# A change to a kernel

A Trainium2 kernel in raw Bass. Each change is traced through the code before it is run; then its result is given, and at the end why.

## The inputs

From the reference program:

~~~python
kernel_name = 'mk_seq_postln_d1_jaxref_r8_c61703'
_drawn_inputs = setup_inputs
def setup_inputs(seed: int=0):
    np.random.seed(seed)
    _w = jnp.asarray
    def _L0_attn_setup():
        import jax, jax.numpy as jnp
        import numpy as np
        D_MODEL = 256
        N_HEADS = 16
        HEAD_DIM = D_MODEL // N_HEADS
        ROPE_THETA = 10000.0
        BATCH = 2
        SEQ_LEN = 256
        def _apply_rope(x):
            S = x.shape[2]
            inv_freq = 1.0 / ROPE_THETA ** (jnp.arange(0, HEAD_DIM, 2, dtype=jnp.float32) / HEAD_DIM)
            t = jnp.arange(S, dtype=jnp.float32)
            freqs = jnp.outer(t, inv_freq)
            cos = jnp.cos(freqs)
            sin = jnp.sin(freqs)
            x1 = x[..., 0::2]
            x2 = x[..., 1::2]
            rot = jnp.stack([x1 * cos - x2 * sin, x1 * sin + x2 * cos], axis=-1)
            return rot.reshape(x.shape)
        key = jax.random.key(seed)
        ks = jax.random.split(key, 5)
        scale = 1.0 / np.sqrt(D_MODEL)
        x = jax.random.normal(ks[0], (BATCH, SEQ_LEN, D_MODEL), dtype=jnp.float32)
        Wq = jax.random.normal(ks[1], (D_MODEL, D_MODEL), dtype=jnp.float32) * scale
        Wk = jax.random.normal(ks[2], (D_MODEL, D_MODEL), dtype=jnp.float32) * scale
        Wv = jax.random.normal(ks[3], (D_MODEL, D_MODEL), dtype=jnp.float32) * scale
        Wo = jax.random.normal(ks[4], (D_MODEL, D_MODEL), dtype=jnp.float32) * scale
        return {'x': x, 'Wq': Wq, 'Wk': Wk, 'Wv': Wv, 'Wo': Wo}
    _L0_attn_in = _L0_attn_setup()
    def _L0_ffn_setup():
        import jax, jax.numpy as jnp
        import numpy as np
        def _sparsify_2to4(h):
            B, S, I = h.shape
            g = h.reshape(B, S, I // 4, 4)
            a = jnp.abs(g)
            _, idx = jax.lax.top_k(a, 2)
            pos = jnp.arange(4)
            mask = (pos == idx[..., 0:1]) | (pos == idx[..., 1:2])
            return (g * mask.astype(g.dtype)).reshape(B, S, I)
        key = jax.random.key(seed)
        k1, k2, k3, k4 = jax.random.split(key, 4)
        B, S, H, I = (4, 256, 256, 1024)
        x = jax.random.normal(k1, (B, S, H), dtype=jnp.float32)
        w_gate = jax.random.normal(k2, (H, I), dtype=jnp.float32) / np.sqrt(H)
        w_up = jax.random.normal(k3, (H, I), dtype=jnp.float32) / np.sqrt(H)
        w_down = jax.random.normal(k4, (I, H), dtype=jnp.float32) / np.sqrt(I)
        return {'x': x, 'w_gate': w_gate, 'w_up': w_up, 'w_down': w_down}
    _L0_ffn_in = _L0_ffn_setup()
    _d = {'L0_attn_x': _L0_attn_in['x'], 'L0_attn_Wq': _L0_attn_in['Wq'], 'L0_attn_Wk': _L0_attn_in['Wk'], 'L0_attn_Wv': _L0_attn_in['Wv'], 'L0_attn_Wo': _L0_attn_in['Wo'], 'L0_ffn_w_gate': _L0_ffn_in['w_gate'], 'L0_ffn_w_up': _L0_ffn_in['w_up'], 'L0_ffn_w_down': _L0_ffn_in['w_down']}
    _x0 = _d['L0_attn_x']
    _d['L0_attn_x'] = jax.random.normal(jax.random.fold_in(jax.random.key(seed), 1), (8, 512, 256), dtype=_x0.dtype)
    del _x0
    return _d
def setup_inputs(seed=0):
    import zlib
    import numpy as np
    out = dict(_drawn_inputs(seed))
    spreads = {}
    factors = {}
    for name, (base, spread) in spreads.items():
        noise = np.random.default_rng([zlib.crc32(name.encode()), seed]).standard_normal(out[name].shape)
        drawn = base * np.exp(spread * noise) if base else spread * noise
        out[name] = jnp.asarray(drawn.astype(out[name].dtype))
    for name, factor in factors.items():
        out[name] = (out[name] * factor).astype(out[name].dtype)
    return out
~~~

## The kernel

This version passes the check below. Parts that the changes do not touch are left out, as marked.

~~~python
from contextlib import ExitStack
import concourse.bass as bass
from concourse import mybir
f32 = mybir.dt.float32
f32r = mybir.dt.float32r
bf16 = mybir.dt.bfloat16
ALU = mybir.AluOpType
ACT = mybir.ActivationFunctionType
AX = mybir.AxisListType
P = 128
B, S, D = 8, 512, 256
H, DH = 16, 16
I = 1024
NT = S // P
NC = D // P
HH = H // 2
EPS = 1e-5
NEG = -1e30
G4 = 4
NG = H // G4
ROWS = 64
ROWS_MAX = 3 * DH
ROWS_EXP = 3 * DH + 2
SLOTS = 20
STEPS = 20
FILLS = 20
Q3, Q02, Q1 = range(3)
FILL_KIND = [(0, Q3), (0, Q02), (1, Q3), (1, Q02), (0, Q1)]
FILL_AT = -25
# ... lines 30 to 64 stand in the diff
        for op, b, i in misc_at(g):
            bank = BANK[op, i]
            n[bank] += 1
            uses[op, b, i] = n[bank]
    return uses
USES = bank_uses()
# ... lines 71 to 74 left out
class Shared:
    def __init__(self, nc, ctx):
        def sb(name, shape, dt=f32):
            return ctx.enter_context(nc.sbuf_tensor(name, shape, dt))
        def stack(pair):
            flat = pair[:].rearrange("p l c k q -> p (l c k q)")
            return flat.rearrange("p (hh n) -> p hh n", n=S)
# ... lines 82 to 85 left out
        self.ident = sb("ident", [P, P])
        self.y_sb = sb("y_sb", [P, NT, D])
        self.x1_out = ctx.enter_context(nc.semaphore("x1_out"))
        self.gate, self.up = [sb(n, [P, 2, NC, NK, P], f32r) for n in ("w_gate_parts", "w_up_parts")]
        self.q_st0, self.k_st0 = stack(self.gate), stack(self.up)
# ... lines 91 to 102 left out
def attention_phase(nc, x, xT, wqkvT, woT, cos, sin, ffn_weights, q_parts, k_parts, x1, shared):
    ctx = ExitStack()
    with ctx:
        def sb(name, shape, dt=f32):
            return ctx.enter_context(nc.sbuf_tensor(name, shape, dt))
        def sem(name):
            return ctx.enter_context(nc.semaphore(name))
# ... lines 110 to 115 left out
        ident = shared.ident
        ident_b = sb("ident_b", [P, P], bf16)
        mask_b = sb("mask_b", [P, 2, P], bf16)
        mhalf = sb("mhalf", [P, NT])
# ... lines 120 to 132 left out
        nmax = sb("nmax", [P, H, NT])
        nmax_h = sb("nmax_h", [P, H, NT], f32r)
        nmax2 = sb("nmax2", [P, NT, 2 * H])
        nmaxT = sb("nmaxT", [2 * H, S], f32r)
        prob0 = sb("prob0", [P, G4, S])
        prob13 = sb("prob13", [P, G4, S])
        prob2 = sb("prob2", [P, G4, 2 * P])
        oT_sb = sb("oT_sb", [P, NG, S])
        rden = sb("rden", [P, NT, H, 1])
        attn = sb("attn", [P, NT, D])
        aT_h = sb("aT_h", [P, NC, S], f32r)
        aT_l = sb("aT_l", [P, NC, S], f32r)
        y_sb = shared.y_sb
        stats = sb("stats", [P, NT, 6])
# ... lines 147 to 152 stand in the diff
        mi_ps = [ctx.enter_context(nc.psum_tensor(f"mi_ps{i}", [P, S], f32)) for i in range(3)]
        w_in = sem("w_in")
        w_high = sem("w_high")
        w_low = sem("w_low")
# ... lines 157 to 163 left out
        x_in = sem("x_in")
        x_split = sem("x_split")
        mi_full = [sem(f"mi_full{i}") for i in range(3)]
        mi_ev = [sem(f"mi_ev{i}") for i in range(3)]
# ... lines 168 to 174 stand in the diff
        nm_dma = sem("nm_dma")
        ex_done = sem("ex_done")
        ex_act = sem("ex_act")
        masked = sem("masked")
        pv_done = sem("pv_done")
        oT_ev = sem("oT_ev")
        rden_s = sem("rden_s")
        aT_hs = sem("aT_hs")
        stat = sem("stat")
        mv = sem("mv")
        rs = sem("rs")
# ... lines 186 to 198 stand in the diff
        def rope_op(engine, nc_engine, b, n):
            t, k = n // 3, n % 3
            raw = qk_raw[:, t % 2, :].rearrange("p (a h d) -> p a h d", a=2, h=H)
            rot = qk_rot[:, t, :]
            if k == 0:
                wait_evacuated(engine, "QK", b, t)
                if t == 0 and b > 0:
                    wait_made(engine, "T", b - 1, 3)
                nc_engine.tensor_tensor(rot.rearrange("p (a h d) -> p a h d", a=2, h=H), raw,
                                        cos_sb[:, t, :, None, :].broadcast_to([P, 2, H, DH]),
                                        ALU.mult).then_inc(rope, 1)
            elif k == 1:
                if not (b == 0 and t == 0):
                    engine.wait_ge(rope, 3 * NT * b + n - 1)
                nc_engine.tensor_tensor(rope_s[:].rearrange("p (a h d) -> p a h d", a=2, h=H), raw,
                                        sin_sb[:, t, :, None, :].broadcast_to([P, 2, H, DH]),
                                        ALU.mult).then_inc(rope, 1)
            else:
                engine.wait_ge(rope, 3 * NT * b + n)
                nc_engine.tensor_tensor(rot.rearrange("p (n e) -> p n e", e=2),
                                        rot.rearrange("p (n e) -> p n e", e=2),
                                        rope_s[:].rearrange("p (n e) -> p n e", e=2)[:, :, ::-1],
                                        ALU.add).then_inc(rope, 1)
        block = ctx.enter_context(nc.Block())
        @block.sync
        def _(sp):
            sp.dma_start(xT_sb[:], xT[0].rearrange("(c p) n -> p c n", p=P)).then_inc(xT_in, 16)
            wqkv = wqkvT.rearrange("(c p) n -> p c n", p=P)
            sp.dma_start(raw_qk, wqkv[:, :, 0:S]).then_inc(w_in, 16)
            sp.dma_start(raw_v, wqkv[:, :, S:]).then_inc(w_in, 16)
            sp.dma_start(raw_o, woT.rearrange("(c p) n -> p c n", p=P)).then_inc(w_in, 16)
            for dst, src in ((cos_sb, cos), (sin_sb, sin)):
                sp.dma_start(dst[:], src.rearrange("(t p) a d -> p t a d", p=P)).then_inc(w_in, 16)
            sp.wait_ge(ones_s, 1)
            for par in range(2):
                for hp in range(2):
                    lo = ROWS * hp + ROWS_MAX
                    sp.dma_start(k_st[par][lo:lo + 2].bitcast(f32),
                                 ones[:, None, :].broadcast_to([2, HH, S])).then_inc(ones_in, 16)
            def load_xT(b):
                sp.wait_ge(x_split, 2 * b)
                sp.dma_start(xT_sb[:], xT[b].rearrange("(c p) n -> p c n", p=P)).then_inc(xT_in, 16)
# ... lines 241 to 265 stand in the diff
                    sp.wait_ge(ex_done, STEPS * (b - 1))
                for hp in range(2):
                    for e in range(2):
                        row, at = HH * (2 * hp + e), ROWS * hp + ROWS_MAX + e
                        sp.dma_start(q_st[b % 2][at:at + 1].bitcast(f32),
                                     nmaxT[row:row + HH].bitcast(f32)).then_inc(nm_dma, 16)
            def load_x(b):
                if b > 0:
                    sp.wait_ge(x1_out, 16 * b)
                sp.dma_start(y_sb[:], x[b].rearrange("(t p) d -> p t d", p=P)).then_inc(x_in, 16)
            def store_x1(b):
                sp.wait_ge(ln, NT * (b + 1))
                sp.dma_start(x1[b].rearrange("(t p) d -> p t d", p=P), y_sb[:]).then_inc(x1_out, 16)
            def load_ffn_weights():
                sp.wait_ge(pv_done, PV_PER * (B - 1))
                for dst, src in zip(shared.raw_weights(), ffn_weights):
                    sp.dma_start(dst, src).then_inc(shared.weights_in, 16)
# ... lines 283 to 302 stand in the diff
        @block.gpsimd
        def _(pool):
            nc.gpsimd.memset(ident[:], 0.0).then_inc(const_s, 1)
            nc.gpsimd.memset(mask_b[:], 0.0).then_inc(const_s, 1)
            nc.gpsimd.memset(mhalf[:], -0.5).then_inc(const_s, 1)
            pool.wait_ge(const_s, 3)
            nc.gpsimd.affine_select(out=ident[:], in_=ident[:], compare_op=ALU.not_equal, fill=1.0, base=0,
# ... lines 310 to 313 left out
            nc.gpsimd.tensor_copy(ident_b[:], ident[:]).then_inc(idb_s, 1)
            for i in range(2):
                nc.gpsimd.memset(v_sb[i][:], 1.0).then_inc(v_ones, 1)
# ... lines 317 to 323 stand in the diff
                nc.gpsimd.tensor_tensor(xl[b % 2][:], xT_sb[:], xh[b % 2][:].bitcast(f32),
                                        ALU.subtract).then_inc(x_split, 1)
            def keep_causal(block, n):
                nc.gpsimd.affine_select(out=block, in_=block, compare_op=ALU.is_ge, fill=0.0, base=0,
                                        pattern=[[0, n], [1, P]], channel_multiplier=-1).then_inc(masked, 1)
            def mask(b, n):
                s = n % 5
                if s in (1, 3, 4):
                    pool.wait_ge(ex_act, STEPS * b + n + 1)
                if s == 1:
                    keep_causal(prob0[:, :, 0:P], G4)
                elif s == 3:
                    keep_causal(prob13[:, :, 0:P], G4)
# ... lines 337 to 357 stand in the diff
            nc.scalar.activation(xh[0][:], xT_sb[:], ACT.Copy).then_inc(x_split, 1)
            act.wait_ge(w_in, 5 * 16)
            nc.scalar.activation(wqkv_h[:, :, 0:S], raw_qk, ACT.Copy).then_inc(w_high, 1)
            nc.scalar.activation(wqkv_h[:, :, S:], raw_v, ACT.Copy).then_inc(w_high, 1)
            nc.scalar.activation(wo_h[:], raw_o, ACT.Copy).then_inc(w_high, 1)
            def ev_qk(b, t):
                wait_made(act, "QK", b, t)
                if NT * b + t >= 2:
                    act.wait_ge(rope, 3 * (NT * b + t - 2) + 2)
                nc.scalar.activation(qk_raw[:, t % 2, :], bank_of("QK", t)[:], ACT.Copy).then_inc(
                    mi_ev[BANK["QK", t]], 1)
            def ev_v(b, t):
# ... lines 370 to 376 stand in the diff
                                     ACT.Copy).then_inc(mi_ev[BANK["V", t]], 1)
            def high_qkT(b, i):
                wait_made(act, "T", b, i)
                if b > 0 and i % 2 == 0:
                    act.wait_ge(spill[i // 2], PER_SPILL * b)
                nc.scalar.activation(part_h[:, i, :], bank_of("T", i)[:], ACT.Copy).then_inc(qkT_h, 1)
            def ev_nm(b):
                wait_made(act, "nm", b, 0)
                if b > 0:
                    act.wait_ge(nm_dma, PER_NM * b)
                nc.scalar.activation(nmaxT[:], bank_of("nm", 0)[0:2 * H, :], ACT.Copy).then_inc(
                    mi_ev[BANK["nm", 0]], 1)
            def high_aT(b, c):
                wait_made(act, "aT", b, c)
                if b > 0:
                    wait_made(act, "Wo", b - 1, 1)
                nc.scalar.activation(aT_h[:, c, :], bank_of("aT", c)[:], ACT.Copy).then_inc(aT_hs, 1)
            def exp_step(b, n):
                j, s = divmod(n, 5)
                act.wait_ge(ex_done, STEPS * b + n + 1)
                before = PV_PER * b + 2 * j
                if before:
                    act.wait_ge(pv_done, before - 1 if s < 2 else before)
                out = (prob0[:, 0:2, :], prob0[:, 2:4, :], prob13[:, 0:2, :], prob13[:, 2:4, :],
                       prob2[:].rearrange("p (hp r) n -> p hp (r n)", hp=2))[s]
                nc.scalar.activation(out, ex_ps[:], ACT.Exp).then_inc(ex_act, 1)
            def ev_oT(b, j):
                act.wait_ge(pv_done, PV_PER * b + 2 * j + 2)
                if j == 0 and b > 0:
# ... lines 406 to 411 stand in the diff
                for op, b, i in misc_at(g):
                    if op == "QK":
                        ev_qk(b, i)
                    elif op == "V":
                        ev_v(b, i)
                    elif op == "T":
                        high_qkT(b, i)
                    elif op == "nm":
                        ev_nm(b)
                    elif op == "aT":
                        high_aT(b, i)
# ... lines 423 to 428 stand in the diff
            nc.vector.memset(bmax[:], NEG).then_inc(bmax_set, 1)
            dve.wait_ge(x_split, 1)
            nc.vector.tensor_tensor(xl[0][:], xT_sb[:], xh[0][:].bitcast(f32), ALU.subtract).then_inc(x_split, 1)
            dve.wait_ge(w_high, 1)
            nc.vector.tensor_tensor(wqkv_l[:, :, 0:S], raw_qk, wqkv_h[:, :, 0:S].bitcast(f32),
                                    ALU.subtract).then_inc(w_low, 1)
            dve.wait_ge(w_high, 2)
            nc.vector.tensor_tensor(wqkv_l[:, :, S:], raw_v, wqkv_h[:, :, S:].bitcast(f32),
                                    ALU.subtract).then_inc(w_low, 1)
            dve.wait_ge(w_high, 3)
            nc.vector.tensor_tensor(wo_l[:], raw_o, wo_h[:].bitcast(f32), ALU.subtract).then_inc(w_low, 1)
            def block_max(b, f):
                j, (pair, kind) = f // 5, FILL_KIND[f % 5]
                dve.wait_ge(mx_done, FILLS * b + f + 1)
                if b == 0 and f == 0:
                    dve.wait_ge(bmax_set, 1)
# ... lines 445 to 456 stand in the diff
                nc.vector.tensor_reduce(out=nmax[:], in_=bmax[:].rearrange("p h (w s) -> p h w s", w=NT),
                                        axis=AX.X, op=ALU.max, negate=True).then_inc(nm, 1)
                dve.wait_ge(nm, 4 * b + 1)
                nc.vector.tensor_copy(nmax_h[:], nmax[:]).then_inc(nm, 1)
                dve.wait_ge(nm, 4 * b + 2)
                if b > 0:
                    wait_made(dve, "nm", b - 1, 0)
                view = nmax2[:].rearrange("p w (hp e hh) -> p e hp hh w", hp=2, e=2)
                src = [a.rearrange("p (hh hp) w -> p hp hh w", hp=2) for a in (nmax[:], nmax_h[:].bitcast(f32))]
                nc.vector.tensor_copy(view[:, 0], src[1]).then_inc(nm, 1)
                nc.vector.tensor_tensor(view[:, 1], src[0], src[1], ALU.subtract).then_inc(nm, 1)
            def low_qkT(b, i):
                dve.wait_ge(qkT_h, NT * b + i + 1)
                if b > 0 and i % 2 == 0:
                    dve.wait_ge(spill[i // 2], PER_SPILL * b)
                nc.vector.tensor_tensor(part_l[:, i, :], bank_of("T", i)[:], part_h[:, i, :].bitcast(f32),
                                        ALU.subtract).then_inc(mi_ev[BANK["T", i]], 1)
            def normalise(b, t):
                o = bank_of("O", t)[:].rearrange("p (h c) -> p h c", h=H)
                wait_made(dve, "O", b, t)
                if t == 0 and b > 0:
                    wait_made(dve, "aT", b - 1, 1)
                nc.vector.reciprocal(rden[:, t], o[:, :, DH:DH + 1]).then_inc(rden_s, 1)
                dve.wait_ge(rden_s, NT * b + t + 1)
                nc.vector.tensor_tensor(attn[:, t, :].rearrange("p (h d) -> p h d", h=H), o[:, :, 0:DH],
                                        rden[:, t].broadcast_to([P, H, DH]), ALU.mult).then_inc(
                                            mi_ev[BANK["O", t]], 1)
            def low_aT(b, c):
                dve.wait_ge(aT_hs, NC * b + c + 1)
                nc.vector.tensor_tensor(aT_l[:, c, :], bank_of("aT", c)[:], aT_h[:, c, :].bitcast(f32),
                                        ALU.subtract).then_inc(mi_ev[BANK["aT", c]], 1)
            def residual(b, u):
                wait_made(dve, "Wo", b, u)
                dve.wait_ge(x_in, 16 * (b + 1))
                y = y_sb[:, 2 * u:2 * u + 2, :]
                nc.vector.tensor_tensor(y, bank_of("Wo", u)[:].rearrange("p (t d) -> p t d", t=2), y,
                                        ALU.add).then_inc(mi_ev[BANK["Wo", u]], 1)
            def statistics(b, u):
                wait_evacuated(dve, "Wo", b, u)
                if b > 0:
                    dve.wait_ge(mv, NT * b)
                for t in (2 * u, 2 * u + 1):
                    nc.vector.bn_stats(stats[:, t, :], y_sb[:, t, :]).then_inc(stat, 1)
            def mean_and_variance(b):
# ... lines 501 to 513 stand in the diff
                for c in range(NC):
                    for a in range(HALVES):
                        views.append([pair[:, part, c, 4 * a:4 * a + 4, :] for part in range(2)] + [v[:, c, a]])
            def split_ffn_weight(n):
                high, low, raw = views[n]
                if n == 0:
                    dve.wait_ge(shared.weights_in, 4 * 16)
                    dve.wait_ge(ex_done, STEPS * (B - 1))
                nc.vector.tensor_copy(high, raw).then_inc(shared.w_parts, 1)
                dve.wait_ge(shared.w_parts, 2 * n + 1)
                nc.vector.tensor_tensor(low, raw, high.bitcast(f32), ALU.subtract).then_inc(shared.w_parts, 1)
            for g in range(G_FROM, G_TO):
                b, f = divmod(g - FILL_AT, SLOTS)
                if 0 <= b < B:
                    block_max(b, f)
# ... lines 529 to 555 stand in the diff
        def _(pe):
            def start_bank(op, b, i):
                before = USES[op, b, i] - 1
                if before:
                    pe.wait_ge(mi_ev[BANK[op, i]], before)
                return bank_of(op, i)
            def three_terms(out, lh, ll, rh, rl):
                terms = [(a, r, c) for c in range(NC) for a, r in ((lh, rh), (lh, rl), (ll, rh))]
                for n, (a, r, c) in enumerate(terms):
                    last = nc.tensor.matmul(out, a(c), r(c), start=n == 0, stop=n == len(terms) - 1)
                return last
            def project_qk(b, t):
                out = start_bank("QK", b, t)
# ... lines 569 to 571 left out
                        pe.wait_ge(w_low, 1)
                tok, par = slice(P * t, P * t + P), b % 2
                three_terms(out[:], lambda c: xh[par][:, c, tok], lambda c: xl[par][:, c, tok],
                            lambda c: wqkv_h[:, c, 0:2 * D], lambda c: wqkv_l[:, c, 0:2 * D]).then_inc(
# ... lines 576 to 582 stand in the diff
                            lambda c: wqkv_h[:, c, 2 * D:], lambda c: wqkv_l[:, c, 2 * D:]).then_inc(
                                mi_full[BANK["V", t]], 1)
            def transpose_qk(b, i):
                out, n = start_bank("T", b, i), T_PART[i]
                if i == 0:
                    pe.wait_ge(rope, 3 * NT * (b + 1))
                for t in range(NT):
                    last = nc.tensor.transpose(out[:, P * t:P * t + P], qk_rot[:, t, P * n:P * n + P], ident[:])
                last.then_inc(mi_full[BANK["T", i]], 1)
            def transpose_maxima(b):
                out = start_bank("nm", b, 0)
                pe.wait_ge(nm, 4 * (b + 1))
                for w, t in enumerate(WTILE):
                    last = nc.tensor.transpose(out[0:2 * H, P * t:P * t + P], nmax2[:, w, :], ident[:])
                last.then_inc(mi_full[BANK["nm", 0]], 1)
            def output_heads(b, t):
                out = start_bank("O", b, t)
                if t == 0:
                    pe.wait_ge(oT_ev, NG * (b + 1))
                for j in range(NG):
                    last = nc.tensor.transpose(out[:, P * j:P * j + P], oT_sb[:, j, P * t:P * t + P], ident[:])
                last.then_inc(mi_full[BANK["O", t]], 1)
            def output_transposes(b, c):
                out = start_bank("aT", b, c)
                if c == 0:
                    for t in range(NT):
                        wait_evacuated(pe, "O", b, t)
                for t in range(NT):
                    last = nc.tensor.transpose(out[:, P * t:P * t + P], attn[:, t, P * c:P * c + P], ident[:])
                last.then_inc(mi_full[BANK["aT", c]], 1)
            def output_product(b, u):
                out = start_bank("Wo", b, u)
                if u == 0:
                    for c in range(NC):
                        wait_evacuated(pe, "aT", b, c)
                    if b == 0:
                        pe.wait_ge(w_low, 3)
                for v in range(2):
                    tok = slice(P * (2 * u + v), P * (2 * u + v) + P)
                    last = three_terms(out[:, D * v:D * v + D], lambda c: aT_h[:, c, tok], lambda c: aT_l[:, c, tok],
                                       lambda c: wo_h[:, c, :], lambda c: wo_l[:, c, :])
# ... lines 624 to 645 stand in the diff
                    return last
                if kind == Q3:
                    last = scores(0, hh, 3)
                elif kind == Q02:
                    scores(0, hh, 0)
                    last = scores(P, hh, 2)
                else:
                    scores(0, 2 * j, 1)
                    last = scores(2 * P, 2 * j + 1, 1)
                last.then_inc(mx_done, 1)
            def score_step(b, n):
                j, s = divmod(n, 5)
                par = b % 2
                if STEPS * b + n:
                    pe.wait_ge(ex_act, STEPS * b + n)
# ... lines 661 to 663 left out
                def scores(at, hh, kt):
                    for hp in range(2):
                        rows = slice(ROWS * hp, ROWS * hp + ROWS_EXP)
                        last = nc.tensor.matmul(ex_ps[:, hp, at:at + S - P * kt],
                                                k_st[par][rows, hh, P * kt:P * kt + P],
                                                q_st[par][rows, hh, P * kt:], start=True, stop=True)
                    return last
                if s < 2:
                    last = scores(0, 2 * j + s, 0)
                elif s < 4:
                    scores(0, 2 * j + s - 2, 1)
                    last = scores(3 * P, 2 * j + s - 2, 3)
                else:
                    scores(0, 2 * j, 2)
                    last = scores(2 * P, 2 * j + 1, 2)
                last.then_inc(ex_done, 1)
            def pv_product(b, j, kt, probs):
                for g in range(G4):
                    last = nc.tensor.matmul(pv_ps[32 * g:32 * g + 32, P * kt:], v_sb[b % 2][:, kt, G4 * j + g, :],
                                            probs(g), start=kt == 0, stop=kt == 2, skip_group_check=True)
                return last
            def pv_first(b, j):
                if j == 0:
                    for t in range(NT):
                        wait_evacuated(pe, "V", b, t)
                if NG * b + j:
                    pe.wait_ge(oT_ev, NG * b + j)
                pe.wait_ge(masked, MASKS * b + 4 * j + 1)
                pv_product(b, j, 0, lambda g: prob0[:, g, :]).then_inc(pv_done, 1)
            def pv_rest(b, j):
                pe.wait_ge(masked, MASKS * b + 4 * j + 4)
# ... lines 695 to 697 left out
            def stay_warm(n):
                pe.wait_ge(mx_read, FILLS * B)
                for _ in range(n):
                    nc.tensor.matmul(mx_ps[:, 0, :], wqkv_h[:, 0, 0:P], wqkv_h[:, 0, 0:S], start=True, stop=True)
            pe.wait_ge(idb_s, 1)
            for g in range(G_FROM, G_TO):
                b, f = divmod(g - FILL_AT, SLOTS)
                if 0 <= b < B:
                    max_scores(b, f)
                if 0 <= g < SLOTS * B:
                    score_step(g // SLOTS, g % SLOTS)
# ... lines 709 to 741 left out
def ffn_phase(nc, x1, out, shared):
    ctx = ExitStack()
    with ctx:
        def sb(name, shape, dt=f32):
            return ctx.enter_context(nc.sbuf_tensor(name, shape, dt))
        def sem(name):
            return ctx.enter_context(nc.semaphore(name))
# ... lines 749 to 752 left out
        ident = shared.ident
        mhalf = sb("mhalf2", [P, NT])
# ... lines 755 to 759 left out
        y_sb = [shared.xT_sb[:].rearrange("p c (t d) -> p (c t) d", d=D), shared.y_sb[:]]
# ... lines 761 to 767 left out
        vare = sb("vare2", [P, NT])
        meanvar = [sb(f"meanvar2_{i}", [P, NT, 2]) for i in range(2)]
        rstd = [sb(f"rstd2_{i}", [P, NT]) for i in range(2)]
        mrstd = [sb(f"mrstd{i}", [P, NT]) for i in range(2)]
# ... lines 772 to 794 left out
        mv = sem("f_mv")
        rs = sem("f_rs")
        ln = sem("f_ln")
# ... lines 798 to 807 left out
        def _(sp):
# ... lines 809 to 835 left out
        def _(pool):
# ... lines 837 to 842 left out
            def layer_norm(b, par):
                wait_apart(pool, spare_pool, mv, NT * (b + 1))
                nc.gpsimd.tensor_scalar(vare[:], meanvar[par][:, :, 1], EPS, None, ALU.add).then_inc(rs, 1)
                pool.wait_ge(rs, LN_STEPS * b + 1)
                nc.gpsimd.tensor_tensor(rstd[par][:], vare[:], mhalf[:], ALU.pow).then_inc(rs, 1)
                pool.wait_ge(rs, LN_STEPS * b + 2)
                nc.gpsimd.tensor_tensor(mrstd[par][:], meanvar[par][:, :, 0], rstd[par][:], ALU.mult).then_inc(rs, 1)
                wait_apart(pool, spare_pool, rs, LN_STEPS * b + 3)
                nc.gpsimd.tensor_scalar(mrstd[par][:], mrstd[par][:], -1.0, None, ALU.mult).then_inc(rs, 1)
# ... lines 852 to 861 left out
        def _(act):
# ... lines 863 to 884 left out
            def apply_norm(b, par):
                act.wait_ge(rs, LN_STEPS * (b + 1))
                for t in range(NT):
                    nc.scalar.activation(y_sb[par][:, t, :], y_sb[par][:, t, :], ACT.Identity, bias=mrstd[par][:, t:t + 1],
                                         scale=rstd[par][:, t:t + 1]).then_inc(ln, 1)
# ... lines 890 to 922 left out
        def _(dve):
# ... lines 924 to 1027 left out
        def _(pe):
            def project(b, k, par):
                first = isinstance(b, int) and b == 0 and k < 2
                if k == 0:
                    pe.wait_ge(xt_l, NC * (b + 1))
                for dst, wh, wl, read, inc in ((g_ps, wg_h, wg_l, silu_s, g_done), (u_ps, wu_h, wu_l, h_s, u_done)):
# ... lines 1034 to 1036 left out
                    for c in range(NC):
                        for w, xx in ((wh, xh), (wh, xl), (wl, xh)):
                            last = nc.tensor.matmul(dst[k % 2][:], w[:, c, k, :], xx[par][:, c, :],
# ... lines 1040 to 1062 left out
            def down(b, t, par):
# ... lines 1064 to 1070 left out
                for k in range(NK):
                    for hm, w in ((hm_h, wd_h), (hm_h, wd_l), (hm_l, wd_h)):
                        last = nc.tensor.matmul(d_ps[t % 2][:, 0:D], hm[par][:, k, tok], w[:, k, :],
# ... lines 1074 to 1076 left out
            def transpose_x(b, c, first=False):
# ... lines 1078 to 1081 left out
                for t in range(NT):
                    last = nc.tensor.transpose(x_bank(b, c)[:, P * t:P * t + P], xr[:, t, P * c:P * c + P], ident[:])
# ... lines 1084 to 1142 left out
~~~

## The check

Each version is built for the chip and then run in the instruction-level simulator with its race detector on. The run must end, and the outputs must be finite and agree with the reference within bounds. A version can fail by a data race, a semaphore race, a deadlock, NaN or inf, wrong values, a read of memory that it has not written, or a refusal by the build. The simulator fills memory that was never written with NaN and refuses most reads of bytes that still belong to an earlier tile. The race detector takes semaphore waits and drains, with what follows from them, as order. Queue order serves between TensorE's matmuls and transposes, except in the row-tile case below; on another engine it does not order a compute instruction's write after an earlier compute instruction's read, whatever the distance. It also counts as data races, when nothing orders them, two engines on one PSUM bank and 32-partition quadrant, reads included; two matmuls from different row tiles of one tiling mode into one bank and quadrant; and two Pool instructions in which different Q7 cores both read or both write the same 16 partitions, the cores being counted from each operand's start partition. A wait on an engine's compute instruction covers its earlier compute instructions. Most reads of SBUF or PSUM bytes last written under another tensor's name are refused, padding included.

## Change 1, to the kernel above

~~~diff
--- before.py
+++ after.py
@@ -30,35 +30,42 @@
 WTILE = [0, 2, 1, 3]
 WIN = 3
 FIRST = {Q3: 9, Q02: 2, Q1: 6}
-MISC = {
-    0: [("QK", 3, -40)],
-    2: [("O", 0, 22), ("O", 1, 22), ("O", 2, 22)],
-    4: [("O", 3, 24), ("T", 0, -36)],
-    5: [("T", 1, -35), ("V", 0, -15)],
-    7: [("T", 2, -33), ("V", 1, -13)],
-    9: [("T", 3, -31), ("V", 2, -11)],
-    10: [("V", 3, -10), ("aT", 0, 30), ("aT", 1, 30)],
-    12: [("Wo", 0, 32)],
-    14: [("Wo", 1, 34)],
-    15: [("QK", 0, -45)],
-    17: [("QK", 1, -43), ("nm", 0, -3)],
-    19: [("QK", 2, -41)],
-}
-BANK = {("QK", 3): 0, ("O", 0): 1, ("O", 1): 2, ("O", 2): 0, ("O", 3): 1, ("T", 0): 2, ("T", 1): 0, ("V", 0): 1,
-        ("T", 2): 2, ("V", 1): 0, ("T", 3): 1, ("V", 2): 2, ("V", 3): 0, ("aT", 0): 1, ("aT", 1): 2, ("Wo", 0): 0,
-        ("Wo", 1): 1, ("QK", 0): 2, ("QK", 1): 0, ("nm", 0): 1, ("QK", 2): 2}
-AT = {(op, i): at for found in MISC.values() for op, i, at in found}
+MISC = [
+    ("Wo", 1, 40), ("V", 0, -18), ("V", 1, -18), ("T", 0, -37), ("V", 2, -16), ("V", 3, -16), ("T", 1, -35),
+    ("O", 0, 25), ("O", 1, 27), ("O", 2, 27), ("O", 3, 28), ("T", 2, -31), ("T", 3, -31), ("QK", 0, -50),
+    ("QK", 1, -48), ("QK", 2, -46), ("QK", 3, -45), ("nm", 0, -4), ("aT", 0, 37), ("aT", 1, 37), ("Wo", 0, 39),
+]
+BANK = {(op, i): n % 3 for n, (op, i, _) in enumerate(MISC)}
 T_PART = [0, 2, 1, 3]
+V_FIRST, V_LAST = 0, 3
 PV_FIRST_AT, PV_REST_AT = 3, 6
-ROPE_AT = [-44, -44, -43, -42, -42, -41, -40, -40, -39, -39, -38, -38]
-SPLIT_AT = [-49, -48]
-G_FROM, G_TO = AT["QK", 0], SLOTS * (B - 1) + 42
+ROPE_AT = [-49, -49, -48, -47, -47, -46, -45, -45, -44, -44, -43, -43]
+SPLIT_AT = [-54, -53]
+QUARTER_AT = [-32, -30, -25, -20]
+QK_1 = [-50, -49, -48, -47]
+T_1 = [-44, -43, -42, -41]
+QUARTER_0 = [-33, -33, -29, -29]
+QUARTER_1 = [-41, -41, -39, -39]
+NM_0, PLACE_0 = -6, -5
+LN_AT = [47, 48]
+G_FROM, G_TO = -50, SLOTS * (B - 1) + 51
 WARM_FROM, WARM, WARM_END = SLOTS * (B - 1), 2, 24
+def slot_of(op, b, i):
+    at = next(at for o, n, at in MISC if (o, n) == (op, i))
+    if b == 0 and op == "nm":
+        at = NM_0
+    if b == 1 and op == "QK":
+        at = QK_1[i]
+    if b == 1 and op == "T":
+        at = T_1[i]
+    return SLOTS * b + at
 def batch_at(g, at):
     b, r = divmod(g - at, SLOTS)
     return b if r == 0 and 0 <= b < B else None
+def batches_of(g, op, i, later=0):
+    return [b for b in range(B) if slot_of(op, b, i) + later == g]
 def misc_at(g):
-    return [(op, batch_at(g, at), i) for op, i, at in MISC.get(g % SLOTS, ()) if batch_at(g, at) is not None]
+    return [(op, b, i) for op, i, _ in MISC for b in batches_of(g, op, i)]
 def bank_uses():
     uses, n = {}, [0] * 3
     for g in range(G_FROM, G_TO):
@@ -147,6 +154,7 @@
         meanvar = sb("meanvar", [P, NT, 2])
         vare = sb("vare", [P, NT])
         rstd = sb("rstd", [P, NT])
+        mrstd = sb("mrstd", [P, NT])
         mx_ps = ctx.enter_context(nc.psum_tensor("mx_ps", [P, 2, S], f32))
         ex_ps = ctx.enter_context(nc.psum_tensor("ex_ps", [P, 2, S], f32))
         pv_ps = ctx.enter_context(nc.psum_tensor("pv_ps", [P, S], f32))
@@ -168,7 +176,7 @@
         rope = sem("rope")
         qkT_h = sem("qkT_h")
         spill = [sem(f"spill{i}") for i in range(2)]
-        stack = [sem(f"stack{i}") for i in range(2)]
+        stack = [sem(f"stack{i}") for i in range(NG)]
         mx_done = sem("mx_done")
         mx_read = sem("mx_read")
         nm = sem("nm")
@@ -186,13 +194,15 @@
         ln = sem("ln")
         x1_out = shared.x1_out
         PER_SPILL, PER_STACK, PER_NM = 4 * 16, 8 * 16, 4 * 16
-        PV_PER, MASKS = 2 * NG, 4 * NG
+        PV_PER, MASKS, LN_PER = 2 * NG, 4 * NG, 4
         def bank_of(op, i):
             return mi_ps[BANK[op, i]]
         def wait_made(engine, op, b, i):
             engine.wait_ge(mi_full[BANK[op, i]], USES[op, b, i])
         def wait_evacuated(engine, op, b, i):
             engine.wait_ge(mi_ev[BANK[op, i]], USES[op, b, i])
+        def fill_banks(b, f):
+            return ex_ps if b == 0 and f % 2 else mx_ps
         raw_qk = prob0[:, 0:NC, :]
         raw_v = prob13[:, 0, :].rearrange("p (c n) -> p c n", c=NC)
         raw_o = prob13[:, 1, :].rearrange("p (c n) -> p c n", c=NC)
@@ -241,25 +251,26 @@
             def spill_part(b, i):
                 n = T_PART[i]
                 if i % 2 == 0 and b >= 2:
-                    sp.wait_ge(stack[i // 2], PER_STACK * (b - 1))
+                    for j in (i, i + 1):
+                        sp.wait_ge(stack[j], PER_STACK * (b - 1))
                 dst = (q_parts, k_parts)[n // 2][b % 2, 8 * (n % 2):8 * (n % 2) + 8]
                 e_h, e_l = ((1, 0), (0, 1))[n // 2]
                 sp.wait_ge(qkT_h, NT * b + i + 1)
                 sp.dma_start(dst[:, DH * e_h:DH * e_h + DH], part_h[:, i, :].bitcast(f32)).then_inc(spill[i // 2], 16)
                 wait_evacuated(sp, "T", b, i)
                 sp.dma_start(dst[:, DH * e_l:DH * e_l + DH], part_l[:, i, :].bitcast(f32)).then_inc(spill[i // 2], 16)
-            def fill_stack(b, half):
-                sp.wait_ge(spill[half], PER_SPILL * (b + 1))
+            def fill_stack(b, j):
+                sp.wait_ge(spill[j // 2], PER_SPILL * (b + 1))
                 if b >= 2:
-                    sp.wait_ge(ex_done, STEPS * (b - 2) + 10 * (half + 1))
-                hh = slice(4 * half, 4 * half + 4)
+                    sp.wait_ge(ex_done, STEPS * (b - 2) + 5 * (j + 1))
+                hh = slice(2 * j, 2 * j + 2)
                 for dst, parts, places in ((q_st[b % 2], q_parts[b % 2], ((0, 0, 2 * DH), (2 * DH, DH, DH))),
                                            (k_st[b % 2], k_parts[b % 2], ((0, 0, DH), (DH, 0, 2 * DH)))):
                     for hp in range(2):
                         src = parts.rearrange("(hh hp) r n -> hp r hh n", hp=2)[hp]
                         for to, at, n in places:
                             lo = ROWS * hp + to
-                            sp.dma_start(dst[lo:lo + n, hh].bitcast(f32), src[at:at + n, hh]).then_inc(stack[half], 16)
+                            sp.dma_start(dst[lo:lo + n, hh].bitcast(f32), src[at:at + n, hh]).then_inc(stack[j], 16)
             def place_maxima(b):
                 wait_evacuated(sp, "nm", b, 0)
                 if b >= 2:
@@ -283,20 +294,24 @@
                 sp.wait_ge(x1_out, 16)
                 sp.dma_start(shared.xr(), x1[0].rearrange("(t p) d -> p t d", p=P)).then_inc(shared.xr_in, 16)
             for g in range(G_FROM, G_TO):
-                if (b := batch_at(g, -2)) is not None:
+                if (b := batch_at(g, -2)) is not None and b > 0:
                     place_maxima(b)
+                if g == PLACE_0:
+                    place_maxima(0)
                 for i in range(4):
-                    if (b := batch_at(g, AT["T", i] + 1)) is not None:
+                    for b in batches_of(g, "T", i, later=1):
                         spill_part(b, i)
-                if (b := batch_at(g, -31)) is not None:
-                    fill_stack(b, 0)
-                if (b := batch_at(g, -20)) is not None:
-                    fill_stack(b, 1)
-                if (b := batch_at(g, -58)) is not None and b > 0:
+                for j in range(NG):
+                    for b in range(B):
+                        if g == SLOTS * b + {0: QUARTER_0, 1: QUARTER_1}.get(b, QUARTER_AT)[j]:
+                            fill_stack(b, j)
+                if (b := batch_at(g, -60)) is not None and b > 1:
                     load_xT(b)
-                if (b := batch_at(g, 22)) is not None:
+                if g == G_FROM + 1:
+                    load_xT(1)
+                if (b := batch_at(g, 30)) is not None:
                     load_x(b)
-                if (b := batch_at(g, 39)) is not None:
+                if (b := batch_at(g, 49)) is not None:
                     store_x1(b)
                 if g == SLOTS * (B - 1) + 2:
                     load_ffn_weights()
@@ -317,7 +332,7 @@
             def split_high(b):
                 pool.wait_ge(xT_in, 16 * (b + 1))
                 if b >= 2:
-                    wait_made(pool, "V", b - 2, 3)
+                    wait_made(pool, "V", b - 2, V_LAST)
                 nc.gpsimd.tensor_scalar(xh[b % 2][:], xT_sb[:], 1.0, None, ALU.mult).then_inc(x_split, 1)
             def split_low(b):
                 pool.wait_ge(x_split, 2 * b + 1)
@@ -337,21 +352,31 @@
                     keep_causal(prob13[:, :, 3 * P:], G4)
                 elif s == 4:
                     keep_causal(prob2[:, :, 0:P], G4)
+            def layer_norm(b):
+                pool.wait_ge(mv, NT * (b + 1))
+                if b > 0:
+                    pool.wait_ge(ln, NT * b)
+                nc.gpsimd.tensor_scalar(vare[:], meanvar[:, :, 1], EPS, None, ALU.add).then_inc(rs, 1)
+                pool.wait_ge(rs, LN_PER * b + 1)
+                nc.gpsimd.tensor_tensor(rstd[:], vare[:], mhalf[:], ALU.pow).then_inc(rs, 1)
+                pool.wait_ge(rs, LN_PER * b + 2)
+                nc.gpsimd.tensor_tensor(mrstd[:], meanvar[:, :, 0], rstd[:], ALU.mult).then_inc(rs, 1)
+                pool.wait_ge(rs, LN_PER * b + 3)
+                nc.gpsimd.tensor_scalar(mrstd[:], mrstd[:], -1.0, None, ALU.mult).then_inc(rs, 1)
+            split_high(1)
+            split_low(1)
             for g in range(G_FROM, G_TO):
-                if (b := batch_at(g, SPLIT_AT[0])) is not None and b > 0:
+                if (b := batch_at(g, SPLIT_AT[0])) is not None and b > 1:
                     split_high(b)
-                if (b := batch_at(g, SPLIT_AT[1])) is not None and b > 0:
+                if (b := batch_at(g, SPLIT_AT[1])) is not None and b > 1:
                     split_low(b)
                 for n, at in enumerate(ROPE_AT):
-                    if (b := batch_at(g, at)) is not None and b > 0:
+                    if (b := batch_at(g, at)) is not None and b > 1:
                         rope_op(pool, nc.gpsimd, b, n)
                 if 0 <= g < SLOTS * B:
                     mask(g // SLOTS, g % SLOTS)
-                if (b := batch_at(g, 37)) is not None:
-                    pool.wait_ge(mv, NT * (b + 1))
-                    nc.gpsimd.tensor_scalar(vare[:], meanvar[:, :, 1], EPS, None, ALU.add).then_inc(rs, 1)
-                    pool.wait_ge(rs, 2 * b + 1)
-                    nc.gpsimd.tensor_tensor(rstd[:], vare[:], mhalf[:], ALU.pow).then_inc(rs, 1)
+                if (b := batch_at(g, 43)) is not None:
+                    layer_norm(b)
         @block.scalar
         def _(act):
             act.wait_ge(xT_in, 16)
@@ -370,7 +395,7 @@
                 wait_made(act, "V", b, t)
                 if b < 2:
                     act.wait_ge(v_ones, b + 1)
-                elif t == 0:
+                elif t == V_FIRST:
                     act.wait_ge(pv_done, PV_PER * (b - 1))
                 nc.scalar.activation(v_sb[b % 2][:, t, :, 0:DH],
                                      bank_of("V", t)[:, 0:D].rearrange("p (h d) -> p h d", h=H),
@@ -406,6 +431,11 @@
                     for t in range(NT):
                         wait_made(act, "O", b - 1, t)
                 nc.scalar.activation(oT_sb[:, j, :], pv_ps[:], ACT.Copy).then_inc(oT_ev, 1)
+            def apply_norm(b, u):
+                act.wait_ge(rs, LN_PER * (b + 1))
+                for t in (2 * u, 2 * u + 1):
+                    nc.scalar.activation(y_sb[:, t, :], y_sb[:, t, :], ACT.Identity, bias=mrstd[:, t:t + 1],
+                                         scale=rstd[:, t:t + 1]).then_inc(ln, 1)
             for g in range(G_FROM, G_TO):
                 if 0 <= g < SLOTS * B:
                     exp_step(g // SLOTS, g % SLOTS)
@@ -423,6 +453,9 @@
                 for j in range(NG):
                     if (b := batch_at(g, 5 * j + PV_REST_AT)) is not None:
                         ev_oT(b, j)
+                for u in range(2):
+                    if (b := batch_at(g, LN_AT[u])) is not None:
+                        apply_norm(b, u)
         @block.vector
         def _(dve):
             nc.vector.memset(ones[:], 1.0).then_inc(ones_s, 1)
@@ -445,12 +478,12 @@
                 at = FIRST[kind]
                 if kind == Q1:
                     out = bmax[:, 4 * j:4 * j + 4, at:at + 2].rearrange("p (r hp) n -> p hp r n", hp=2)
-                    src = mx_ps[:].rearrange("p hp (r n k) -> p hp r n k", r=2, n=2)
+                    src = fill_banks(b, f)[:].rearrange("p hp (r n k) -> p hp r n k", r=2, n=2)
                 else:
                     n = {Q3: 1, Q02: 4}[kind]
                     head = 4 * j + 2 * pair
                     out = bmax[:, head:head + 2, at:at + n]
-                    src = mx_ps[:].rearrange("p hp (n k) -> p hp n k", n=n)
+                    src = fill_banks(b, f)[:].rearrange("p hp (n k) -> p hp n k", n=n)
                 nc.vector.tensor_reduce(out=out, in_=src, axis=AX.X, op=ALU.max).then_inc(mx_read, 1)
             def negate_max(b):
                 dve.wait_ge(mx_read, FILLS * (b + 1))
@@ -501,13 +534,8 @@
                 for t in range(NT):
                     dve.wait_ge(stat, NT * b + t + 1)
                     if b > 0:
-                        dve.wait_ge(ln, NT * b)
+                        dve.wait_ge(rs, LN_PER * b)
                     nc.vector.bn_aggr(meanvar[:, t, :], stats[:, t, :]).then_inc(mv, 1)
-            def apply_norm(b, u):
-                dve.wait_ge(rs, 2 * (b + 1))
-                for t in (2 * u, 2 * u + 1):
-                    nc.vector.tensor_scalar(y_sb[:, t, :], y_sb[:, t, :], meanvar[:, t, 0:1], rstd[:, t:t + 1],
-                                            ALU.subtract, ALU.mult).then_inc(ln, 1)
             views = []
             for pair, raw in zip((shared.gate, shared.up), shared.raw_weights()):
                 v = raw.rearrange("p c (a q j) -> p c a j q", a=HALVES, j=4)
@@ -529,27 +557,25 @@
                 if (b := batch_at(g, -6)) is not None:
                     negate_max(b)
                 for t in range(NT):
-                    if batch_at(g, AT["QK", t]) == 0:
-                        for k in range(3):
-                            rope_op(dve, nc.vector, 0, 3 * t + k)
+                    for b in batches_of(g, "QK", t):
+                        if b < 2:
+                            for k in range(3):
+                                rope_op(dve, nc.vector, b, 3 * t + k)
                 for i in range(4):
-                    if (b := batch_at(g, AT["T", i] + 1)) is not None:
+                    for b in batches_of(g, "T", i, later=1):
                         low_qkT(b, i)
                 for t in range(NT):
-                    if (b := batch_at(g, AT["O", t] + 1)) is not None:
+                    for b in batches_of(g, "O", t, later=1):
                         normalise(b, t)
                 for c in range(NC):
-                    if (b := batch_at(g, AT["aT", c] + 1)) is not None:
+                    for b in batches_of(g, "aT", c, later=1):
                         low_aT(b, c)
                 for u in range(2):
-                    if (b := batch_at(g, AT["Wo", u] + 1)) is not None:
+                    for b in batches_of(g, "Wo", u, later=1):
                         residual(b, u)
                         statistics(b, u)
-                if (b := batch_at(g, 36)) is not None:
+                if (b := batch_at(g, 42)) is not None:
                     mean_and_variance(b)
-                for u in range(2):
-                    if (b := batch_at(g, 38 + u)) is not None:
-                        apply_norm(b, u)
                 if 0 <= g - SLOTS * (B - 1) - 5 < 8:
                     split_ffn_weight(g - SLOTS * (B - 1) - 5)
         @block.tensor
@@ -576,7 +602,7 @@
                                 mi_full[BANK["QK", t]], 1)
             def project_v(b, t):
                 out = start_bank("V", b, t)
-                if b == 0 and t == 0:
+                if b == 0 and t == V_FIRST:
                     pe.wait_ge(w_low, 2)
                 tok, par = slice(P * t, P * t + P), b % 2
                 three_terms(out[:, 0:D], lambda c: xh[par][:, c, tok], lambda c: xl[par][:, c, tok],
@@ -624,22 +650,23 @@
                 last.then_inc(mi_full[BANK["Wo", u]], 1)
             def max_masks(b, f):
                 kind = FILL_KIND[f % 5][1]
-                if FILLS * b + f:
-                    pe.wait_ge(mx_read, FILLS * b + f)
+                before = FILLS * b + f - (1 if b == 0 else 0)
+                if before > 0:
+                    pe.wait_ge(mx_read, before)
                 first, step = {Q3: (3, 1), Q02: (0, 3), Q1: (1, 2)}[kind]
                 for hp in range(2):
-                    diagonals = mx_ps[:, hp, :].rearrange("p (n k) -> p n k", n=NT)[:, first:NT:step, :]
+                    diagonals = fill_banks(b, f)[:, hp, :].rearrange("p (n k) -> p n k", n=NT)[:, first:NT:step, :]
                     nc.tensor.matmul(diagonals, ident_b[:], mask_b[:, 0:1 if kind == Q3 else 2, :], start=True,
                                      stop=False, skip_group_check=True)
             def max_scores(b, f):
                 j, (pair, kind) = f // 5, FILL_KIND[f % 5]
                 hh, par = 2 * j + pair, b % 2
-                if f in (0, 10):
-                    pe.wait_ge(stack[f // 10], PER_STACK * (b + 1))
+                if f % 5 == 0:
+                    pe.wait_ge(stack[f // 5], PER_STACK * (b + 1))
                 def scores(at, hh, qt):
                     for hp in range(2):
                         rows = slice(ROWS * hp, ROWS * hp + ROWS_MAX)
-                        last = nc.tensor.matmul(mx_ps[:, hp, at:at + (qt + 1) * P],
+                        last = nc.tensor.matmul(fill_banks(b, f)[:, hp, at:at + (qt + 1) * P],
                                                 q_st[par][rows, hh, P * qt:P * qt + P],
                                                 k_st[par][rows, hh, 0:(qt + 1) * P], start=False, stop=True,
                                                 skip_group_check=True)
~~~

### Trace

**Step 1. Inventory, in diff order.**
- Tables: `MISC` is a list, `BANK` is `n % 3`, batches 0 and 1 get their own slots, and the loop is g = -50..190.
- `mrstd` adds 16 bytes per partition.
- `stack` goes from 2 semaphores to `NG` = 4.
- `LN_PER = 4`; `fill_banks` sends odd fills of batch 0 to `ex_ps`.
- SP: `spill_part` waits on two stacks, `fill_stack` works by quarters, and `load_xT`, `load_x`, `store_x1` and `place_maxima` move.
- Pool: `V_LAST`, a four-op `layer_norm`, `split_high(1)`/`split_low(1)` up front, rope only for b > 1.
- ACT: `V_FIRST`, and `apply_norm` on `y_sb`.
- DVE: `fill_banks` reads, bn_aggr waits `rs`, rope for batches 0 and 1, new slots.
- PE: `V_FIRST`, `before` in `max_masks`, `stack[f // 5]`.

**Step 2. Bank rotation.** The banks are Wo1 0, V0 1, V1 2, T0 0, V2 1, V3 2, T1 0, O0 1, O1 2, O2 0, O3 1, T2 2, T3 0, QK0-3 1,2,0,1, nm 2, aT 0,1, Wo0 2. `bank_uses` counts in `misc_at` order, and `start_bank` waits `mi_ev` for `USES - 1`. Use k+1 therefore starts only after evacuation k, and neither `mi_full` nor `mi_ev` can be met by the wrong increment.

**Step 3. Can the prologue deadlock?** Batch 1 QK is at g = -30..-27 and T at -24..-21. QK(1,1), bank 2, needs T(0,2) evacuated. DVE does that at -30, after rope(1,0), which needs T(0,3) made (PE, -31) and QK(1,0) evacuated. T(1,1), bank 0, at -23 needs T(1,0) evacuated. DVE does that at -23 after block_max f=2, whose `max_scores` stands before T(1,1) on PE. T(1,3) needs T(1,1), evacuated at -22 in the same manner. `ev_qk(1,2)` needs rope >= 14, supplied by DVE at -30 and -29. There is no cycle. In a middle trip, O2 (phase 7) is evacuated at 8 and T3 takes bank 0 at 9; aT at 17 is evacuated at 18, before Wo0 at 19.

**Step 4. Batch 0 fills in `ex_ps`.** For b=0, `before = f - 1`: f=2 waits 1 read (fill 0, the same tensor), and f=19 waits 18 (fill 17). Could score step 0 overwrite fill 19 unread? `max_masks(1, 0)` waits `mx_read >= 20`. Its call stands in left-out lines, but it must precede the b=1 `max_scores` at g = -5, ahead of g = 0 on PE. That wait protects the bank.

**Step 5. Layer norm.** Pool ops wait `rs` at 4b+1, 4b+2 and 4b+3, and ACT waits 4(b+1). Pool waited `mv`, a DVE increment after the residual and bn_stats, so the ACT write of `y_sb` follows them. Rewriting `rstd`/`mrstd` waits `ln >= 4b`; rewriting `meanvar` waits `rs >= 4b`. `store_x1(b)` at 20b+49 waits `ln`, and `load_x(b+1)` at 20b+50 waits `x1_out`. All operands are SBUF with [P,1] scalars, legal on ScalarE.

**Step 6. Splits and ropes.** `load_xT(1)` waits `x_split >= 2`; Pool waits `xT_in >= 32`, then `x_split >= 3`. Rope(1,0) waits T(0,3) made before rewriting `qk_rot`. These are ordered.

**Step 7. Quarter contents.** A call issues 2 tensors x 2 hp x 2 places = 8 DMAs, 128 counts, equal to `PER_STACK`. Quarter j holds hh 2j and 2j+1, and fills 5j..5j+4 read those. For b >= 2, `sp.wait_ge(ex_done, STEPS * (b - 2) + 5 * (j + 1))` covers the old readers. Parts T0/T1 hold hh 0-3, hence the waits on stacks 0 and 1.

**Step 8. Are stack increments of successive batches kept apart?** PE waits `stack[j] >= 128(b+1)` at f = 5j. If batch b+1's DMAs can be in flight before batch b's have all landed and been waited for, their increments can meet that wait.
For b >= 2, `fill_stack(b, j)` waits for score step 5j+4 of batch b-2, at PE slot 20(b-2)+5j+4. The batch b-1 stack wait is at PE slot 20(b-2)+5j-5, earlier. That wait has passed, so the steady state is clean.

**Step 9. Batch 1 has no `ex_done` wait.** SP issues `fill_stack(0,1)` at g = -33 and `fill_stack(1,1)` at 20-41 = -21. The latter's only wait is `spill[0] >= 128`, which depends on T(1,0) and T(1,1), at PE slots -24 and -23. PE's `wait_ge(stack[1], 128)` stands at f=5, g = -25+5 = -20, after both.
For j=0 the PE wait is at -25, before T(1,0), so that quarter is ordered.

**Step 10. Does another chain order j=1?** The last SP call before `fill_stack(1,1)` is `spill_part(1,2)` at g = -21, which waits for T(1,2)'s evacuation. DVE does that at g = -21, after block_max(0,4), so it implies only fills 0-4. Those need `stack[0]` alone. `spill_part` waits on `stack` only for b >= 2, and ACT's `high_qkT(1, i)` waits on `spill >= 64`, not on `stack`. `load_xT(1)` and rope do not involve it. Nothing orders the completion of batch 0's `stack[1]` DMAs before batch 1's issue.
The Trainium skill's DMA page says completion is not FIFO per issuing engine, and that two DMAs in flight sharing a semaphore can satisfy a count early. So `stack[1] >= 128` can be met by part of batch 0 plus part of batch 1.

**Step 11. Other quarters.** `fill_stack(1,2)` and `(1,3)` at g = -19 follow `spill_part(1,3)`, whose evacuation follows block_max(0,5). PE waits on `stack[2]` at -15 and `stack[3]` at -10, both later. They are open too. The old slots put batch 1's halves at -11 and 0, and their `spill` waits depended on T parts that PE made after its waits at -25 and -15, so the early `T_1` and `QUARTER_1` together open this.

**Step 12. Weighing.** Values would probably be right in simulated time, since twelve slots separate the two fills. The missing order is structural, however, and for these increments the detector counts only waits and drains, with what follows from them. The resulting unordered `q_st[0]`/`k_st[0]` reads are a consequence; the first fault is the ambiguous `stack[1] >= 128`. No deadlock or illegal operand appeared. The forecast is a semaphore race on `stack[1]`, with a pass possible only if the detector treats one queue's DMAs as ordered.

Verdict before the run: it fails with a semaphore race (chance of passing: 17 in 100).

### Result

The version failed with a semaphore race.

~~~text
SemaphoreRace: SP (I-139) increments semaphore 127:stack1 from 128 to 144 and is not ordered after PE (I-3114)'s wait for it >= 128, which can be met by SP (I-83) (incremented it to 16), SP (I-84) (incremented it to 32), SP (I-85) (incremented it to 48), SP (I-86) (incremented it to 64), SP (I-87) (incremented it to 80), SP (I-88) (incremented it to 96), SP (I-89) (incremented it to 112), SP (I-90) (incremented it to 128) and also by SP (I-84) (incremented it to 32), SP (I-85) (incremented it to 48), SP (I-86) (incremented it to 64), SP (I-87) (incremented it to 80), SP (I-88) (incremented it to 96), SP (I-89) (incremented it to 112), SP (I-90) (incremented it to 128) and this update: on hardware the wait may pass after either.
~~~

## Trying a fix

Steps 9 to 11 found it: PE's I-3114 waits for stack1 >= 128, and batch 1's I-139 can replace one of I-83 to I-90. Separately, `("O", 3, 28)` closes a cycle: `ev_oT(b + 1, 0)` at 20b+26 awaits O3, whose PE slot's score step awaits ACT's next `exp_step`.

~~~diff
--- before.py
+++ after.py
@@ -33,5 +33,5 @@
 MISC = [
     ("Wo", 1, 40), ("V", 0, -18), ("V", 1, -18), ("T", 0, -37), ("V", 2, -16), ("V", 3, -16), ("T", 1, -35),
-    ("O", 0, 25), ("O", 1, 27), ("O", 2, 27), ("O", 3, 28), ("T", 2, -31), ("T", 3, -31), ("QK", 0, -50),
+    ("O", 0, 25), ("O", 1, 27), ("O", 2, 27), ("O", 3, 27), ("T", 2, -31), ("T", 3, -31), ("QK", 0, -50),
     ("QK", 1, -48), ("QK", 2, -46), ("QK", 3, -45), ("nm", 0, -4), ("aT", 0, 37), ("aT", 1, 37), ("Wo", 0, 39),
 ]
@@ -262,4 +262,6 @@
             def fill_stack(b, j):
                 sp.wait_ge(spill[j // 2], PER_SPILL * (b + 1))
+                if b == 1:
+                    sp.wait_ge(stack[j], PER_STACK)
                 if b >= 2:
                     sp.wait_ge(ex_done, STEPS * (b - 2) + 5 * (j + 1))
~~~

Batch 1's increments now follow all eight of batch 0's in every quarter. SP issued those earlier, so the wait cannot block forever. At slot 27, O3 needs only O0's evacuation at 26, and the score step needs only `exp_step` of 26, so ACT is released. Bank order and use counts stay as they were. The remaining risk is another hidden fault in the moved slots or in left-out lines. Chance of passing: 82 in 100.

The patched version passed the check.

The pass confirms that the semaphore race is gone, in the simulator and not on a chip. The wait on `stack[j]` cures it in quarters 1 to 3 (quarter 0 was already ordered), and holds back batch 1's fill of a quarter, with SP's later DMAs, until batch 0's fill of it has landed. O3 at slot 27 was not tested alone, so the deadlock rests on the code. PE's own call for O3 is not printed; it is taken to stand in the left-out lines after `score_step`.

## Why change 1 failed

An increment that a wait did not count, and that could replace a counted one, must come after the wait or after the counted increments. The message and the DMA page of the Trainium skill give the reason: DMAs in flight on one semaphore can fill a count early, so a chip could read stale stack rows. The old slots -11 and 0 followed PE's waits. For the cycle: an in-order engine may not wait for work that is queued behind a step which itself waits for that engine's later work; O slots 22 and 24 preceded 26.

The trace in hindsight. The forecast was right, and by the true cause. Steps 9 and 10 decided it.

- Step 12 is false: "No deadlock or illegal operand appeared". By the code, ACT slot 26 and PE slot 28 wait on each other, though no run showed it. Step 5 looked at layer norm, and step 3 at the prologue and a few bank handovers of a middle trip, so the moved O slots (25 to 28) against `ev_oT` were never traced.
- Step 10 is false: "The last SP call before `fill_stack(1,1)` is `spill_part(1,2)`". It is `fill_stack(1,0)`, in the same slot, and it adds no order between the two fills of `stack[1]`.
- Step 3 is false: rope >= 14 supplied "at -30 and -29". Slot -30 alone reaches 15.

Step 4 placed `max_masks(1, 0)` in left-out lines. The failing result settles step 12's doubt: issue from one engine does not order batch 1's increments after batch 0's for the detector. The patched version orders them by a wait on the semaphore itself.

To carry over. When DMA refills that share a semaphore are moved earlier, check that a wait chain puts each refill's issue after the consumer's wait for the previous fill, or after that fill's full count. When PE work is moved later, check each ACT wait on it against the `ex_act` and `ex_done` handshake.
